# Second-phase data movement: a permuted row order for the expert outputs and the final store, contiguous landing buffers, an earlier combining schedule, and a finer load of group 1's down weights

A Trainium2 kernel in raw Bass, reviewed for correctness before it was run.

## The reference

~~~python
import numpy as np
import jax
import jax.numpy as jnp
def _softmax(x, axis=-1):
    return jax.nn.softmax(x, axis=axis)
def _gelu(x):
    return jax.nn.gelu(x, approximate=True)
def _silu(x):
    return jax.nn.silu(x)
def _sigmoid(x):
    return jax.nn.sigmoid(x)
def _layernorm(x, axis=-1, eps=1e-05):
    m = jnp.mean(x, axis=axis, keepdims=True)
    v = jnp.var(x, axis=axis, keepdims=True)
    return (x - m) / jnp.sqrt(v + eps)
def _scatter_add(tgt, idx, src, axis=0):
    return tgt.at[idx].add(src)
def _segment_sum(src, seg, n):
    return jax.ops.segment_sum(src, seg, n)
kernel_name = 'mk_seq_postln_d1_jaxref_r4_fa05a4'
def setup_inputs(seed: int=0):
    np.random.seed(seed)
    _w = jnp.asarray
    def _L0_attn_setup():
        import jax, jax.numpy as jnp
        import numpy as np
        D_MODEL = 256
        NHEAD = 16
        HEAD_DIM = D_MODEL // NHEAD
        def _rope(x, sin, cos):
            half = x.shape[-1] // 2
            x1, x2 = (x[..., :half], x[..., half:])
            rotated = jnp.concatenate([-x2, x1], axis=-1)
            return x * cos + rotated * sin
        key = jax.random.key(seed)
        ks = jax.random.split(key, 9)
        s = 0.02
        x = jax.random.normal(ks[0], (2, 512, D_MODEL), dtype=jnp.float32)
        Wq = jax.random.normal(ks[1], (D_MODEL, D_MODEL), dtype=jnp.float32) * s
        bq = jnp.zeros((D_MODEL,), jnp.float32)
        Wk = jax.random.normal(ks[2], (D_MODEL, D_MODEL), dtype=jnp.float32) * s
        bk = jnp.zeros((D_MODEL,), jnp.float32)
        Wv = jax.random.normal(ks[3], (D_MODEL, D_MODEL), dtype=jnp.float32) * s
        bv = jnp.zeros((D_MODEL,), jnp.float32)
        Wo = jax.random.normal(ks[4], (D_MODEL, D_MODEL), dtype=jnp.float32) * s
        bo = jnp.zeros((D_MODEL,), jnp.float32)
        return {'x': x, 'Wq': Wq, 'bq': bq, 'Wk': Wk, 'bk': bk, 'Wv': Wv, 'bv': bv, 'Wo': Wo, 'bo': bo}
    _L0_attn_in = _L0_attn_setup()
    def _L0_ffn_setup():
        import jax, jax.numpy as jnp
        from jax import lax
        import numpy as np
        D_MODEL = 256
        HIDDEN = 128
        N_EXPERTS = 32
        TOP_K = 2
        B, S = (1, 1024)
        def _moe_group(x2, router_w, wg, wu, wd, top_k):
            T = x2.shape[0]
            n_experts = router_w.shape[1]
            logits = x2 @ router_w
            scores = jax.nn.softmax(logits, axis=-1)
            expert_weights, expert_indices = lax.top_k(scores, top_k)
            flat_e = expert_indices.reshape(-1)
            flat_w = expert_weights.reshape(-1)
            flat_t = jnp.repeat(jnp.arange(T), top_k)
            order = jnp.argsort(flat_e)
            tok = flat_t[order]
            xs = x2[tok]
            group_sizes = jnp.bincount(flat_e, length=n_experts).astype(jnp.int32)
            gate = lax.ragged_dot(xs, wg, group_sizes)
            up = lax.ragged_dot(xs, wu, group_sizes)
            ys = lax.ragged_dot(jax.nn.silu(gate) * up, wd, group_sizes)
            ys = ys * flat_w[order][:, None]
            return jnp.zeros_like(x2).at[tok].add(ys)
        key = jax.random.key(seed)
        ks = jax.random.split(key, 9)
        w = lambda k, shape: jax.random.normal(k, shape, dtype=jnp.float32) * 0.02
        return {'x': jax.random.normal(ks[0], (B, S, D_MODEL), dtype=jnp.float32), 'router_w0': w(ks[1], (D_MODEL, N_EXPERTS)), 'wg0': w(ks[2], (N_EXPERTS, D_MODEL, HIDDEN)), 'wu0': w(ks[3], (N_EXPERTS, D_MODEL, HIDDEN)), 'wd0': w(ks[4], (N_EXPERTS, HIDDEN, D_MODEL)), 'router_w1': w(ks[5], (D_MODEL, N_EXPERTS)), 'wg1': w(ks[6], (N_EXPERTS, D_MODEL, HIDDEN)), 'wu1': w(ks[7], (N_EXPERTS, D_MODEL, HIDDEN)), 'wd1': w(ks[8], (N_EXPERTS, HIDDEN, D_MODEL))}
    _L0_ffn_in = _L0_ffn_setup()
    _d = {'L0_attn_x': _L0_attn_in['x'], 'L0_attn_Wq': _L0_attn_in['Wq'], 'L0_attn_bq': _L0_attn_in['bq'], 'L0_attn_Wk': _L0_attn_in['Wk'], 'L0_attn_bk': _L0_attn_in['bk'], 'L0_attn_Wv': _L0_attn_in['Wv'], 'L0_attn_bv': _L0_attn_in['bv'], 'L0_attn_Wo': _L0_attn_in['Wo'], 'L0_attn_bo': _L0_attn_in['bo'], 'L0_ffn_router_w0': _L0_ffn_in['router_w0'], 'L0_ffn_wg0': _L0_ffn_in['wg0'], 'L0_ffn_wu0': _L0_ffn_in['wu0'], 'L0_ffn_wd0': _L0_ffn_in['wd0'], 'L0_ffn_router_w1': _L0_ffn_in['router_w1'], 'L0_ffn_wg1': _L0_ffn_in['wg1'], 'L0_ffn_wu1': _L0_ffn_in['wu1'], 'L0_ffn_wd1': _L0_ffn_in['wd1']}
    _x0 = _d['L0_attn_x']
    _d['L0_attn_x'] = jax.random.normal(jax.random.fold_in(jax.random.key(seed), 1), (8, 1024, 256), dtype=_x0.dtype)
    del _x0
    return _d
def reference(L0_attn_x, L0_attn_Wq, L0_attn_bq, L0_attn_Wk, L0_attn_bk, L0_attn_Wv, L0_attn_bv, L0_attn_Wo, L0_attn_bo, L0_ffn_router_w0, L0_ffn_wg0, L0_ffn_wu0, L0_ffn_wd0, L0_ffn_router_w1, L0_ffn_wg1, L0_ffn_wu1, L0_ffn_wd1):
    def _L0_attn_ref(x, Wq, bq, Wk, bk, Wv, bv, Wo, bo):
        import jax, jax.numpy as jnp
        import numpy as np
        D_MODEL = 256
        NHEAD = 16
        HEAD_DIM = D_MODEL // NHEAD
        def _rope(x, sin, cos):
            half = x.shape[-1] // 2
            x1, x2 = (x[..., :half], x[..., half:])
            rotated = jnp.concatenate([-x2, x1], axis=-1)
            return x * cos + rotated * sin
        B, L, D = x.shape
        H, Dh = (NHEAD, HEAD_DIM)
        q = (x @ Wq.T + bq).reshape(B, L, H, Dh)
        k = (x @ Wk.T + bk).reshape(B, L, H, Dh)
        v = (x @ Wv.T + bv).reshape(B, L, H, Dh)
        inv_freq = 1.0 / 10000.0 ** (jnp.arange(0, Dh, 2, dtype=jnp.float32) / Dh)
        t = jnp.arange(L, dtype=jnp.float32)
        freqs = jnp.einsum('i,j->ij', t, inv_freq)
        emb = jnp.concatenate([freqs, freqs], axis=-1)
        cos = jnp.cos(emb)[None, :, None, :]
        sin = jnp.sin(emb)[None, :, None, :]
        q = _rope(q, sin, cos)
        k = _rope(k, sin, cos)
        scores = jnp.einsum('bqhd,bkhd->bhqk', q, k) / jnp.sqrt(jnp.float32(Dh))
        attn = jax.nn.softmax(scores, axis=-1)
        out = jnp.einsum('bhqk,bkhd->bqhd', attn, v).reshape(B, L, D)
        return out @ Wo.T + bo
    def _L0_ffn_ref(x, router_w0, wg0, wu0, wd0, router_w1, wg1, wu1, wd1):
        import jax, jax.numpy as jnp
        from jax import lax
        import numpy as np
        D_MODEL = 256
        HIDDEN = 128
        N_EXPERTS = 32
        TOP_K = 2
        B, S = (1, 1024)
        def _moe_group(x2, router_w, wg, wu, wd, top_k):
            T = x2.shape[0]
            n_experts = router_w.shape[1]
            logits = x2 @ router_w
            scores = jax.nn.softmax(logits, axis=-1)
            expert_weights, expert_indices = lax.top_k(scores, top_k)
            flat_e = expert_indices.reshape(-1)
            flat_w = expert_weights.reshape(-1)
            flat_t = jnp.repeat(jnp.arange(T), top_k)
            order = jnp.argsort(flat_e)
            tok = flat_t[order]
            xs = x2[tok]
            group_sizes = jnp.bincount(flat_e, length=n_experts).astype(jnp.int32)
            gate = lax.ragged_dot(xs, wg, group_sizes)
            up = lax.ragged_dot(xs, wu, group_sizes)
            ys = lax.ragged_dot(jax.nn.silu(gate) * up, wd, group_sizes)
            ys = ys * flat_w[order][:, None]
            return jnp.zeros_like(x2).at[tok].add(ys)
        b, s, d = x.shape
        x2 = x.reshape(-1, d)
        out0 = _moe_group(x2, router_w0, wg0, wu0, wd0, TOP_K)
        out1 = _moe_group(x2, router_w1, wg1, wu1, wd1, TOP_K)
        out = (out0 * TOP_K + out1 * TOP_K) / (TOP_K + TOP_K)
        return out.reshape(b, s, d)
    x = L0_attn_x
    x = _layernorm(x + _L0_attn_ref(x, L0_attn_Wq, L0_attn_bq, L0_attn_Wk, L0_attn_bk, L0_attn_Wv, L0_attn_bv, L0_attn_Wo, L0_attn_bo), axis=-1)
    x = _layernorm(x + _L0_ffn_ref(x, L0_ffn_router_w0, L0_ffn_wg0, L0_ffn_wu0, L0_ffn_wd0, L0_ffn_router_w1, L0_ffn_wg1, L0_ffn_wu1, L0_ffn_wd1), axis=-1)
    return x
_drawn_inputs = setup_inputs
def setup_inputs(seed=0):
    import zlib
    import numpy as np
    out = dict(_drawn_inputs(seed))
    spreads = {'L0_attn_bq': (0.0, 0.8),
     'L0_attn_bk': (0.0, 0.8),
     'L0_attn_bv': (0.0, 0.1),
     'L0_attn_bo': (0.0, 0.1)}
    factors = {'L0_attn_Wq': 8.0,
     'L0_attn_Wk': 8.0,
     'L0_attn_Wv': 8.0,
     'L0_ffn_router_w0': 8.0,
     'L0_ffn_wg0': 8.0,
     'L0_ffn_wu0': 8.0,
     'L0_ffn_wd0': 8.0,
     'L0_ffn_router_w1': 8.0,
     'L0_ffn_wg1': 8.0,
     'L0_ffn_wu1': 8.0,
     'L0_ffn_wd1': 8.0}
    for name, (base, spread) in spreads.items():
        noise = np.random.default_rng([zlib.crc32(name.encode()), seed]).standard_normal(out[name].shape)
        drawn = base * np.exp(spread * noise) if base else spread * noise
        out[name] = jnp.asarray(drawn.astype(out[name].dtype))
    for name, factor in factors.items():
        out[name] = (out[name] * factor).astype(out[name].dtype)
    return out
~~~

## The kernel before

This version passed the check below.

Parts that the change does not touch are left out, as marked.

~~~python
import numpy as np
import math
import concourse.bass as bass
from concourse import mybir
from contextlib import ExitStack
F32, BF16, I32, U32 = mybir.dt.float32, mybir.dt.bfloat16, mybir.dt.int32, mybir.dt.uint32
F32R = mybir.dt.float32r
ALU, ACT, AX = mybir.AluOpType, mybir.ActivationFunctionType, mybir.AxisListType
P = 128
L, D, H, DH = 1024, 256, 16, 16
DC = D // P
G = 4
HALF = 512
KC = L // P
UPB = H // G
STEPS = (L // HALF) * KC
SPB = UPB * STEPS
LEAD = STEPS + 6
NPART, NTERM = 2, 3
Q_RUNS, K_RUNS = ((0, 0, 1), (1, 0, 2)), ((0, 0, 2), (2, 0, 1))
ROWS = NTERM * DH
XROWS = ROWS + NPART
SIDE = P // 2
PAIRS_U = G // 2
STACK_DMAS = 2 * (len(Q_RUNS) + len(K_RUNS))
FIRST_STACK_DMAS = 2 * NTERM * G
FIRST_X, FIRST_Y = 16 * 3, 16 * 2
NSTK = 3
NBR, NAR, NPR = 3, 2, 3
VW = DH + 1
PV_LAG = 2
TOP12 = -4096
EPS = 1e-5
NE, HID, NG, TOPK = 32, 128, 2, 2
RSQRT_SEED = 0x5F3759DF
def n_tiles(tokens):
    return (tokens * TOPK + NE * (P - 1)) // P
def n_early(tokens):
    return -(-((tokens - L) * TOPK - NE * (P - 1)) // P)
def n_covered(b):
    return ((b + 1) * L * TOPK + NE * (P - 1)) // P
def const_layout(nb):
# ... lines 43 to 47 left out
SBUF_FROM, SBUF_TO = 16512, 229344
WCHUNK = 8
# ... lines 50 to 55 left out
def schedule(nb):
    b_jobs, a_jobs = {}, {}
    put = lambda jobs, t, *job: jobs.setdefault(t, []).append(job)
    for b in range(nb):
# ... lines 60 to 71 left out
        for i in range(KC):
            put(a_jobs, at["O"] + i, "O", b, i)
        for i in range(KC // 2):
            put(b_jobs, at["T"] + i // at["rate"], "T", b, i)
            put(a_jobs, at["L"] + i // at["rate"], "L", b, i)
        put(a_jobs, at["R"], "R", b)
    put(a_jobs, chain_at(nb, nb - 2)["E"], "E")
    return b_jobs, a_jobs
def chain_at(nb, b):
# ... lines 81 to 87 left out
                  rank_sums=50, choices=52, table=53, E=55)
        rate = 2
    return dict({name: end + t for name, t in at.items()}, rate=rate)
def list_at(nb, b, t):
    if b < nb - 3:
        return SPB * (b + 2) + (27 if t < KC - 2 else 38) + LISTS * t, 1
    if b == nb - 3:
        return SPB * (b + 2) + 26 + LISTS * t // 2, 2
    return SPB * (b + 1) + 54 + t, 2
BLANK = 4
TAG = 1 + 2
ROW = D + TAG
NSET = 5
SPILL = 3 * P
LISTS = NG * TOPK
QUARTERS = 4
QUARTER = L // QUARTERS
HEADS, LONE_HEADS = (0, 2, 1, 3), (0, 1, 2, 3)
MAX_STEPS, NORM_STEPS, TOP_STEPS, ROUTE_STEPS, RANK_STEPS = 2, 2 * KC + 13, 2 * KC * NG + 2, 8, 11
SPLIT_STEPS = 8
SPILL_STEPS = 5
LAST_RANK_STEPS = 13
NXG, NXT, NY, NBK = 10, 3, 6, 4
NSP = 2 * NY
DEN_AT, NORM_AT, O_AT, SCALE_AT, T_AT, L_AT, TOP_AT, R_AT = 2, 10, 15, 26, 27, 31, 36, 44
OWNER_AT, LIST_AT, MARK_AT, STAGE_AT, W1_AT = (58, 68), (51, 84), 41, 33, 84
FIRST_AT, LAST_AT, ADD_LAG = 9, 7, 4
AHEAD = 8
NGU, HT_LAG, DOWN_LAG = 3, 2, 3
TWO_Y = OWNER_AT[1] + 4
# ... lines 118 to 121 left out
def list_rows(nb):
    return NE * region(nb) + 2 * SPILL
def scatter_rows(pool, source, g, kk, index, dram):
    return pool.indirect_dma_start(dram["rows"][g], bass.IndirectOffsetOnAxis(ap=index, axis=0), source, None)
def program(nc, nb, dram, cols, width):
# ... lines 127 to 134 left out
    TT = nb * KC
    NT = n_tiles(tokens)
    N = NG * NT
    EARLY = n_early(tokens)
# ... lines 139 to 155 left out
    with ExitStack() as ctx:
        ps = lambda name, shape: ctx.enter_context(nc.psum_tensor(name, shape, F32))
        sem = lambda name: ctx.enter_context(nc.semaphore(name))
# ... lines 159 to 178 left out
        WGU, WD, WE = NE * DC * 2 * HID, D, NE // WCHUNK
# ... lines 180 to 352 left out
        def choose(pool, b):
# ... lines 354 to 363 left out
            for kk in range(TOPK):
                pool.tensor_copy(keep["expert"][:, kk, :, half], by(top_idx[:, :, kk])).then_inc(s_route, 1)
            pool.wait_ge(s_route, at + 5)
            pool.tensor_tensor(weight(1), by(exps[:, n * NE:]), weight(0), ALU.mult).then_inc(s_route, 1)
        def rank_sums(pool, b):
# ... lines 369 to 375 left out
            pool.tensor_tensor(get(totals[:, :]), get(totals[:, :]),
                              keep["counts"][:, b, :, :].unsqueeze(3).to_broadcast([P, NG, NE, KC]), ALU.add).then_inc(s_rank, 1)
            pool.wait_ge(s_rank, at + 4)
            pool.tensor_tensor(keep["counts"][:, b + 1, :, :], keep["counts"][:, b, :, :],
# ... lines 380 to 397 left out
        def spread_inverse(eng, b, heads):
# ... lines 399 to 401 left out
            for h in heads:
                lo = h % (P // DH) * DH
                eng.dma_start(o_den[lo:lo + DH, h * DH // P, :],
                              dram["inv"][b, h:h + 1, :].to_broadcast([DH, L])).then_inc(s_den, 16)
        def first_part(eng, which, part):
            stk = (q_stack, k_stack)[which][0]
# ... lines 408 to 417 left out
        def attention_sync(sp):
# ... lines 419 to 478 left out
            def blank(i):
# ... lines 480 to 483 left out
                if at == 0:
                    spill = dram["rows"][g][NE * region(nb):, :].rearrange("(e r) w -> r e w", e=2)
                    sp.dma_start(spill[0:P], blank_row[:, :].unsqueeze(1).to_broadcast([P, 2, ROW])).then_inc(s_blank, 16)
                sp.dma_start(rows[0:P, at:at + BLANK, :], blank_row[:, :].unsqueeze(1).to_broadcast([P, BLANK, ROW])
                             ).then_inc(s_blank, 16)
# ... lines 489 to 565 left out
        def attention_gpsimd(pool):
# ... lines 567 to 579 left out
            for _, name, args in pool_order:
# ... lines 581 to 598 left out
                elif name == "list":
# ... lines 600 to 609 left out
                    for n, (g, kk) in enumerate((g, kk) for g in range(NG if b < nb - 2 else 1) for kk in range(TOPK)):
                        pool.wait_ge(s_pv, min(step - 1 + n // rate, n_steps))
                        scatter_rows(pool, rows[:, kk, :], g, kk, listed[:, kk, g, at:at + 1], dram).then_inc(s_list[t % 2], 16)
        def attention_scalar(act):
            filled = [0]
# ... lines 615 to 647 left out
            for t in range(first, steps_end):
                if t == k_step(0, 0) + 1:
                    first_stack()
                for k in range(2):
                    if 0 <= t < n_steps:
                        for j in heads_of(t)[2 * k:2 * k + 2]:
# ... lines 654 to 656 left out
                            act.activation(probs[t % NPR][:, j, :], src[:, :], ACT.Exp,
                                           scale=float(DH) ** -0.5).then_inc(s_bdrain, 1)
                    n = t - PV_LAG
                    if k == 0 and 0 <= n < n_steps and n % KC == KC - 1:
# ... lines 661 to 685 left out
        def attention_tensor(pe):
# ... lines 687 to 728 left out
            def maxima_rows(u):
# ... lines 730 to 733 left out
                pe.transpose(out[0:G * KC * NPART, 0:P], max_parts[:, :, :, :].rearrange("p s i n -> p (s i n)"),
                             con("ident")).then_inc(s_bfill, 1)
            def project_out(b, i):
                out = a_tile()
# ... lines 738 to 758 left out
            def early_owners():
                out = a_tile()
                pe.wait_ge(s_owner, 1)
                pe.transpose(out[0:2, 0, 0:P], early_owner[:, :], con("ident")).then_inc(s_afill, 1)
            def score_t(t, j):
                u, s = divmod(t, STEPS)
# ... lines 765 to 800 left out
            for t in range(first, steps_end):
                if t == 0:
                    pe.wait_ge(s_set, NSET)
                ta = t + LEAD
                in_a, in_b = 0 <= ta < n_steps, 0 <= t < n_steps
# ... lines 806 to 835 left out
        def attention_vector(vec):
# ... lines 837 to 890 left out
            def top2(b):
# ... lines 892 to 901 left out
                vec.tensor_tensor(shifted[:, 0:n * NE].rearrange("p (a e) -> p a e", e=NE), logits[:, :, :],
                                  top_val[:, :, 0:1].to_broadcast([P, n, NE]), ALU.subtract).then_inc(s_top, 1)
                yield 6
                vec.tensor_tensor(shifted[:, n * NE:], top_val[:, :, 1], top_val[:, :, 0], ALU.subtract).then_inc(s_top, 1)
# ... lines 906 to 952 left out
            for b in range(nb):
# ... lines 954 to 957 left out
                if b < nb - 1:
                    at = chain_at(nb, b)
                    chores += [(end + 8, 1, recip(b)), (at["norm"], 2, norm(b)), (at["top2"], 3, top2(b)), (at["route"], 4, route(b)),
                               (at["marks"], 4, marks(b)), (at["ranks"], 5, ranks(b)), (at["choices"], 6, ranks_of_choices(b))]
            chores.append((chain_at(nb, nb - 2)["table"], 7, early_table()))
            def between(t):
                held = [name for name, *_ in b_jobs.get(t, []) + a_jobs.get(t, [])]
# ... lines 965 to 972 left out
                while True:
                    ready = [x for x in chores if x[0] <= t and (room > 0 or x[1] == 0)]
                    if not ready:
                        break
                    chore = min(ready, key=lambda x: (x[1] != 0, x[0]))
                    cost = next(chore[2], None)
                    if cost is None:
                        chores.remove(chore)
                    else:
                        room -= cost
            vec.wait_ge(s_par, 16 * 7)
            vec.memset(keep["counts"][:, 0, :, :], float(P)).then_inc(s_set, 1)
            for kk in range(TOPK):
                vec.tensor_scalar(keep["tag"][:, kk, :, 0], con("iota")[:, 0:nb * KC], float(TOPK * P), con("spots")[:, kk:kk + 1],
                                  ALU.mult, ALU.add).then_inc(s_set, 1)
            vec.tensor_copy(tri_bf[:, :], tri).then_inc(s_set, 1)
            vec.tensor_copy(scan_bf[:, :].rearrange("p (n t) -> p n t", t=KC),
                            con("scan").unsqueeze(1).to_broadcast([P, NG * NE, KC])).then_inc(s_set, 1)
            vec.wait_ge(s_set, NSET)
            for which in range(2):
                rotate(vec, 0, 0, which)
                upper(vec, 0, 0, which)
            for which in range(2):
                lower(vec, 0, 0, which)
            for t in range(first, steps_end):
                ta = t + LEAD
                if 0 <= ta < n_steps:
                    u, i = divmod(ta, STEPS)
                    if i == 0 and u >= 2:
                        vec.wait_ge(s_max, MAX_STEPS * (u - 1))
                    for k in range(2):
# ... lines 1004 to 1024 left out
        y_rows = [sb(f"y_rows{i}", [P, D]) for i in range(NY)]
        back = [sb(f"back{i}", [P, TOPK, ROW]) for i in range(NBK)]
        more = Region(o_feat_at, o_feat_at + 16 * L)
        back += [more.tensor(f"back{i}", [P, TOPK, ROW]) for i in range(NBK, 2 * NBK)]
        spare = sb("spare", [P, 2, NG, P])
        owner_row = [sb(f"owner_row{g}", [4, P], I32) for g in range(NG)]
        stats2, mean_var2 = sb("stats2", [P, 2, KC, 6]), sb("mean_var2", [P, 2, KC, 2])
        rstd2, half_var2, newton2, shift2 = (sb(n, [P, 2, KC]) for n in ("rstd2", "half_var2", "newton2", "shift2"))
        spot = [sb(f"spot{i}", [P, 1], I32) for i in range(NSP)]
        weights0, weights1 = Region(w0_at, w1_at), Region(w1_at, t_at)
        w_gu = [weights0.tensor("w_gu0", [P, WGU]), weights1.tensor("w_gu1", [P, WGU])]
        w_d = weights0.tensor("w_d", [P, (NE + WE) * WD])
        down_at = lambda g: (WE if g == 0 else 0) * WD
        acc = w_gu[0][:, :].rearrange("p (t d) -> p t d", d=D)
        pair_of = lambda x: x.rearrange("p (k d) -> p k d", k=TOPK)
        ring = [b[:, :, 0:D] for b in back[0:NBK]] + [pair_of(w_d[:, (NE * WD + i * TOPK * D):(NE * WD + (i + 1) * TOPK * D)]) for i in range(2)]
        at_end = [pair_of(w_gu[1][:, i * TOPK * D:(i + 1) * TOPK * D]) for i in range(KC)]
        cut_room = Region(w1_at, w1_at + 16 * L)
        ones = cut_room.tensor("ones", [P, P])
        cuts_in = [cut_room.tensor(f"cuts_in{h}", [P, P]) for h in range(2)]
        spare_at = cut_room.tensor("spare_at", [P, 2])
        def table_room(room, S, halves):
            return dict(whole=room("whole", [P, S], I32), bounds=room("bounds", [P, NE + S]), ones=room("table_ones", [P, S]),
                        width=room("width", [P, S]), ends=room("ends", [P, S]), off=room("off", [P, S]),
                        below=room("below", [P, halves, S]), picked=room("picked", [P, halves, S]),
                        **{name: room("table_" + name, [P, halves, NE]) for name in ("mine", "part")},
                        **{name: room("table_" + name, [P, halves]) for name in ("ids", "seg", "base", "first", "held", "moved")})
        early_room = Region(totals_at, totals_at + 16 * HALF)
# ... lines 1053 to 1058 left out
        def owner_table(vec, g, early):
# ... lines 1060 to 1065 left out
            part = k["part"][:, :, :]
            each = lambda x, n: x.unsqueeze(1).to_broadcast([P, halves, n])
            of_tile = lambda x, n: x.unsqueeze(2).to_broadcast([P, halves, n])
            expert = early_owner[:, 0:1] if early else owner_of[g][:, 0, :]
            row = early_owner[:, 1:2] if early else owner_of[g][:, 1, :]
# ... lines 1071 to 1125 left out
            if not early:
# ... lines 1127 to 1135 left out
                yield
                step(vec.scalar_tensor_tensor(moved, held, float(region(nb)), moved, ALU.is_gt, ALU.mult))
                yield
                step(vec.tensor_tensor(again_of[g][:, :], first, held, ALU.subtract))
                yield
                step(vec.tensor_tensor(first, held, moved, ALU.add))
                yield
            step(vec.scalar_tensor_tensor(row, expert, float(region(nb)), first, ALU.mult, ALU.add))
            yield
            vec.tensor_scalar(row, row, float(-P), None, ALU.add).then_inc(s_owner if early else s_cuts, 1)
            yield
        ps_x = [ps_a[0][:, i, :].rearrange("p (c q) -> p c q", q=P) for i in range(2)]
        ps_g = [ps_a[1][:, 0, :], ps_a[1][:, 1, :], ps_b[2]]
        ps_h, ps_y, ps_id = ps_b[0], [ps_b[1], ps_o], ps_o
        y_bank = lambda m: ps_y[m % 2 if m >= TWO_Y else 0]
        c_no, c_jobs = {}, {}
        for job, slot in ([(("O", i), O_AT + i) for i in range(KC)] + [(("T", i), T_AT + i) for i in range(KC // 2)]
                          + [(("L", i), L_AT + i) for i in range(KC // 2)] + [(("R", i), R_AT + i) for i in range(2)]
                          + [((name, g), OWNER_AT[g] + i) for g in range(NG) for i, name in ((0, "W"), (2, "C"))]):
            assert slot not in c_jobs and slot >= max(c_jobs, default=0)
            c_no[job] = len(c_no)
            c_jobs[slot] = job
        assert OWNER_AT[0] + 2 < EARLY - NXG
        uses = []
        for t in range(TT):
            b, i = divmod(t, KC)
            uses.append((NT + FIRST_AT + 2 * t, 0, t))
            uses.append((NT + n_covered(b) + LAST_AT + (2 if b < nb - 2 else 1) * i, 1, t))
        uses.sort()
        use_no = {(which, t): n for n, (_, which, t) in enumerate(uses)}
        assert all(use_no[0, t] < use_no[1, t] for t in range(TT))
        in_ring = [n for n, (_, which, t) in enumerate(uses) if not (which and t >= TT - KC)]
        place_of = {n: i for i, n in enumerate(in_ring)}
        added = lambda n: sum(TOPK if which else 1 for _, which, _ in uses[:n + 1])
        s_use = [sem(f"ring_in{i}") for i in range(len(ring))]
        s_end = [sem(f"end_in{i}") for i in range(KC)]
        use_full = {}
        full = [0] * len(ring)
        for n in in_ring:
            full[place_of[n] % len(ring)] += 16
            use_full[n] = full[place_of[n] % len(ring)]
        s_w0, s_d0 = sem("w_gu0_in"), sem("w_d0_in")
        s_w1, s_d1 = [sem(f"w_gu1_in{c}") for c in range(WCHUNK)], [sem(f"w_d1_in{c}") for c in range(WCHUNK)]
        s_cuts = sem("cuts_step")
        s_x = [sem(f"x_rows_in{i}") for i in range(NXG)]
        s_tx, s_xc = sem("x_transposed"), sem("x_cols_made")
        s_gu, s_silu, s_hid = sem("gate_up_done"), sem("gate_made"), sem("hidden_made")
        s_ht, s_htc, s_down, s_yr = sem("hidden_transposed"), sem("hidden_t_made"), sem("down_done"), sem("y_rows_made")
        s_placed = [sem(f"y_placed{i}") for i in range(NY)]
        s_again, s_remarked = [sem(f"stage_again{i}") for i in range(2 * NBK)], sem("stage_remarked")
        s_listed = [sem(f"stage_listed{i}") for i in range(2 * NBK)]
        s_cfill, s_cdrain = sem("chain_filled"), sem("chain_drained")
        s_add, s_norm2, s_stat = sem("row_added"), sem("norm2_step"), sem("row_statistics")
        s_scales, s_fin, s_out = sem("scales_ready"), sem("normalised"), sem("out_written")
        SLOTS = out_at(nb - 1) + 1
        HT_FROM = NT + FIRST_AT
        last_order = [*range(NBK, KC), *range(NBK)]
        relist = [(1, nb - 2, t) for t in range(KC)] + [(g, nb - 1, t) for g in range(NG) for t in last_order]
        staged_at = [t if b == nb - 1 else t % NBK for _, b, t in relist]
        use_of_place = [staged_at[:m + 1].count(staged_at[m]) for m in range(len(relist))]
        def attention_over(eng):
            eng.wait_ge(s_pv, n_steps)
            eng.wait_ge(s_ocp, 2 * n_units)
            eng.wait_ge(s_bdrain, nb_all)
            eng.wait_ge(s_adrain, na_all)
        def load_gate_up(sp, g, c):
            w = WE * DC * 2 * HID
            sp.dma_start(w_gu[g][:, c * w:(c + 1) * w],
                         dram[f"w_gu{g}"][:, c * WE:(c + 1) * WE].rearrange("p e c s h -> p (e c s h)")).then_inc(s_w1[c] if g else s_w0, 16)
        def load_down(sp, g, c):
            at = down_at(g) + c * WE * WD
            sp.dma_start(w_d[:, at:at + WE * WD],
                         dram[f"w_d{g}"][:, c * WE:(c + 1) * WE].rearrange("p e d -> p (e d)")).then_inc(s_d1[c] if g else s_d0, 16)
        def placed(eng, n):
            eng.wait_ge(s_placed[n % NY], 16 * (n // NY + 1))
        def stored(eng, n):
            for i in range(NY):
                placed(eng, n - i)
        def list_used(eng, m):
            eng.wait_ge(s_listed[staged_at[m]], 16 * TOPK * use_of_place[m])
        def all_listed(eng, n):
            for m in range(max(0, n - KC), n):
                list_used(eng, m)
        def owner_at(n):
            if n < EARLY:
                return early_row, 0, 1, n
            g, i = divmod(n, NT)
            return owner_row[g], i // P, 2 + i // P, i % P
        def owners_known(eng, n):
            if n == 0:
                eng.wait_ge(s_adrain, na_all)
            elif n == EARLY:
                eng.wait_ge(s_cdrain, c_no["W", 0] + 1)
            elif n == NT:
                eng.wait_ge(s_cdrain, c_no["W", 1] + 1)
        def load_rows(sp, n):
            g = n // NT
            owners_known(sp, n)
            if n == 0:
# ... lines 1235 to 1252 left out
        def finish_sync(sp):
# ... lines 1254 to 1283 left out
                        sp.wait_ge(s_x1, 16 * nb)
                    load_stage(m)
            def weights():
                for i, c in enumerate((0, 1, 4, 5, 6, 7, 2, 3)):
                    yield W1_AT + 6 * i
                    if i == 0:
                        sp.wait_ge(s_cdrain, len(c_no))
                        load_down(sp, 1, 0)
                    if c == 2:
                        all_listed(sp, 3 * KC - NBK)
                    load_gate_up(sp, 1, c)
                for c in range(1, WCHUNK):
                    yield NT + DOWN_LAG + c
                    if c == 1:
                        sp.wait_ge(s_down, NT)
                    load_down(sp, 1, c)
            def combined():
                for n, (slot, which, t) in enumerate(uses):
                    yield slot
                    if n == 0:
                        sp.wait_ge(s_gu, NT)
                        stored(sp, NT - 1)
                    if which == 0:
                        rows = dram["y"][0]
                    else:
                        rows = dram["y"][1]
                        if t % KC == 0:
                            stored(sp, NT + n_covered(t // KC) - 1)
                    rows = rows[t * P * TOPK:(t + 1) * P * TOPK, :].rearrange("(p k) d -> p k d", k=TOPK)
                    if n in place_of:
                        r = place_of[n] % len(ring)
                        if place_of[n] >= len(ring):
                            sp.wait_ge(s_add, added(in_ring[place_of[n] - len(ring)]))
                        sp.dma_start(ring[r], rows).then_inc(s_use[r], 16)
                    else:
                        if t % KC == 0:
                            sp.wait_ge(s_gu, N)
                        sp.dma_start(at_end[t % KC], rows).then_inc(s_end[t % KC], 16)
            def written():
                for b in range(nb):
                    yield out_at(b)
                    sp.wait_ge(s_fin, KC * (b + 1))
                    sp.dma_start(dram["out"][b].rearrange("(t p) d -> p t d", p=P),
                                 acc[:, b * KC:(b + 1) * KC, :]).then_inc(s_out, 16)
            going = [paced(x()) for x in (chain, stages, weights, combined, written)]
            for n in range(2, SLOTS + AHEAD):
                if n < N:
                    load_rows(sp, n)
                for run in going:
                    run(n - AHEAD)
            sp.wait_ge(s_out, 16 * nb)
        def finish_gpsimd(pool):
            def place_y(n):
                pool.wait_ge(s_yr, n + 1)
                pool.indirect_dma_start(dram["y"][n // NT],
                                        bass.IndirectOffsetOnAxis(ap=spot[n % NSP][:, :], axis=0),
                                        y_rows[n % NY][:, :], None).then_inc(s_placed[n % NY], 16)
            def mark(m):
                g, b, t = relist[m]
                n, i = b * KC + t, staged_at[m]
                pool.wait_ge(s_again[i], 16 * use_of_place[m])
                pool.tensor_copy(back[i][:, :, D:ROW], keep["tag"][:, :, n, :]).then_inc(s_remarked, 1)
            def scatter(m, kk):
                g, b, t = relist[m]
                half, i = b % 2 * KC + t, staged_at[m]
                scatter_rows(pool, back[i][:, kk, :], g, kk, listed[:, kk, g, half:half + 1], dram).then_inc(s_listed[i], 16)
            def listing():
                for m in range(KC):
# ... lines 1352 to 1379 left out
        def finish_scalar(act):
# ... lines 1381 to 1393 left out
            def rows_out(m):
                act.wait_ge(s_down, m + 1)
                if m == NT:
                    act.wait_ge(s_yr, NT)
                if m >= NY:
                    placed(act, m - NY)
# ... lines 1400 to 1449 left out
        def finish_tensor(pe):
            b = nb - 1
            def transpose_x(n):
# ... lines 1453 to 1457 left out
                for dc in range(DC):
                    ins = pe.transpose(ps_x[n % 2][:, dc, :], x_rows[n % NXG][:, dc * P:(dc + 1) * P], con("ident"))
                ins.then_inc(s_tx, 1)
            def gate_up(n, e):
                g, i = divmod(n, NT)
                if n == 0:
                    pe.wait_ge(s_w0, 16 * WCHUNK)
                elif g == 1 and i < NE and i % WE == 0:
                    pe.wait_ge(s_w1[i // WE], 16)
                pe.wait_ge(s_xc, n + 1)
                if n >= NGU:
# ... lines 1469 to 1471 left out
                                    w_gu[g][:, bass.ds(e * (DC * 2 * HID) + dc * 2 * HID, 2 * HID)],
                                    start=dc == 0, stop=dc == DC - 1)
                ins.then_inc(s_gu, 1)
            def transpose_h(n):
                pe.wait_ge(s_hid, n + 1)
                if n > 0:
                    pe.wait_ge(s_htc, n)
                pe.transpose(ps_h[:, 0:P], hidden[n % NGU][:, :], con("ident")).then_inc(s_ht, 1)
            def down(n, e):
                g, i = divmod(n, NT)
                if n == 0:
                    pe.wait_ge(s_d0, 16 * WCHUNK)
                elif g == 1 and i < NE and i % WE == 0:
                    pe.wait_ge(s_d1[i // WE], 16)
                pe.wait_ge(s_htc, n + 1)
                if n == TWO_Y + 1:
                    pe.wait_ge(s_cdrain, len(c_no))
                elif n > 0:
                    pe.wait_ge(s_yr, n if n <= TWO_Y else n - 1)
                pe.matmul(y_bank(n)[:, 0:D], hidden_t[n % 2][:, :], w_d[:, bass.ds(e * D + down_at(g), D)],
                          start=True, stop=True).then_inc(s_down, 1)
            def project_out(i):
                pe.wait_ge(s_norm2, 2 * DC)
                for c in range(DC):
                    ins = pe.matmul(ps_id[:, 0:D], o_feat[b % 2][:, c, i * P:(i + 1) * P], w_o[:, c, :],
                                    start=c == 0, stop=c == DC - 1)
                ins.then_inc(s_cfill, 1)
            def transpose_x1(i):
                pe.wait_ge(s_scaled, KC * b + 2 * (i + 1))
                for a in range(2):
                    for dc in range(DC):
                        at = (a * DC + dc) * P
                        ins = pe.transpose(ps_id[:, at:at + P], y[:, 2 * i + a, dc * P:(dc + 1) * P], con("ident"))
                ins.then_inc(s_cfill, 1)
            def route(i):
# ... lines 1507 to 1511 left out
            def count(i):
                pe.wait_ge(s_route, ROUTE_STEPS * nb)
                for kk in range(TOPK):
                    ins = pe.matmul(ps_id[:, :], (ones_bf, tri_bf)[i][:, :], hot[kk][:, :, :, :].rearrange("p g t e -> p (g t e)"),
                                    start=kk == 0, stop=kk == TOPK - 1)
                ins.then_inc(s_cfill, 1)
            def owners(g):
                pe.wait_ge(s_cuts, 3 * g + 1)
                pe.transpose(ps_id[0:4, 0:P], owner_of[g][:, :, :].rearrange("p w h -> p (w h)"), con("ident")).then_inc(s_cfill, 1)
            def cuts(g):
                pe.wait_ge(s_cuts, 3 * g + 3)
# ... lines 1523 to 1562 left out
        def finish_vector(vec):
# ... lines 1564 to 1598 left out
            def chain():
# ... lines 1600 to 1636 left out
                vec.tensor_tensor(shifted[:, 0:n_log * NE].rearrange("p (a e) -> p a e", e=NE), logits[:, :, :],
                                  top_val[:, :, 0:1].to_broadcast([P, n_log, NE]), ALU.subtract).then_inc(s_top, 1)
                vec.tensor_tensor(shifted[:, n_log * NE:], top_val[:, :, 1], top_val[:, :, 0], ALU.subtract).then_inc(s_top, 1)
                for i in range(n_log):
# ... lines 1641 to 1672 left out
                vec.tensor_tensor(get(totals[:, :]), get(totals[:, :]),
                                  keep["counts"][:, b, :, :].unsqueeze(3).to_broadcast([P, NG, NE, KC]), ALU.add).then_inc(s_rank, 1)
                vec.tensor_tensor(keep["counts"][:, nb, :, :], keep["counts"][:, b, :, :],
                                  get(incl[:, :])[:, :, :, KC - 1], ALU.add).then_inc(s_rank, 1)
# ... lines 1677 to 1686 left out
                vec.wait_ge(s_spill, 2)
                vec.tensor_tensor(move[:, :, :], number, spilling[:, :].unsqueeze(2).to_broadcast([P, NG, NE]), ALU.is_equal).then_inc(s_spill, 1)
                vec.wait_ge(s_spill, 3)
                vec.tensor_scalar(move[:, :, :], move[:, :, :], float(SPILL), float((NE + 1) * region(nb) - home(nb)), ALU.mult, ALU.add).then_inc(s_spill, 1)
                vec.wait_ge(s_spill, 4)
                vec.scalar_tensor_tensor(move[:, :, :], number, float(-region(nb)), move[:, :, :], ALU.mult, ALU.add).then_inc(s_spill, 1)
                yield R_AT + 4
                vec.wait_ge(s_spill, SPILL_STEPS)
                vec.wait_ge(s_rank, at + 5)
                vec.tensor_scalar(far, rr, float(region(nb)), None, ALU.is_ge).then_inc(s_rank, 1)
                vec.wait_ge(s_rank, at + 6)
                vec.tensor_tensor(far, far, keep["spill"][:, :, :].unsqueeze(2).to_broadcast([P, NG, KC, NE]),
# ... lines 1699 to 1719 left out
                for g in range(NG):
# ... lines 1721 to 1727 left out
                    for h in range(2):
                        vec.tensor_scalar(cuts_in[h][:, :], con("ident"), again_of[g][:, h:h + 1], None, ALU.mult).then_inc(s_cuts, 1)
                        vec.tensor_scalar(spare_at[:, h:h + 1], con("pid"), float(tokens * TOPK + h * P * P), None, ALU.add).then_inc(s_table, 1)
                    table_steps[0] += 2
                    vec.wait_ge(s_table, table_steps[0])
# ... lines 1733 to 1767 left out
            def combined():
                for n, (slot, which, t) in enumerate(uses):
# ... lines 1770 to 1781 left out
                    for kk in range(TOPK):
                        if kk:
                            vec.wait_ge(s_add, added(n) - TOPK + kk)
                        vec.tensor_tensor(acc[:, t, :], rows[:, kk, :], acc[:, t, :], ALU.add).then_inc(s_add, 1)
                    vec.wait_ge(s_add, added(n))
                    vec.bn_stats(stats2[:, t // KC % 2, t % KC, :], acc[:, t, :]).then_inc(s_stat, 1)
# ... lines 1788 to 1834 left out
def inverse_root(vec, s_done, at, var, rstd, half_var, scratch):
# ... lines 1836 to 1840 left out
    vec.wait_ge(s_done, at + 2)
    vec.tensor_scalar(rstd[:, :].bitcast(I32), rstd[:, :].bitcast(I32), -1.0, float(RSQRT_SEED), ALU.mult, ALU.add).then_inc(s_done, 1)
    yield 1
    for i in range(3):
# ... lines 1845 to 1853 left out
def tables(nb):
    cols, width = const_layout(nb)
    out = np.zeros((P, width), np.float32)
    trig = np.zeros((P, 2, L), np.float32)
    put = lambda name, v: out.__setitem__((slice(None), slice(cols[name][0], cols[name][0] + cols[name][1])), v)
    inv_freq = (np.float32(1.0) / np.float32(10000.0) ** (np.arange(0, DH, 2, dtype=np.float32) / np.float32(DH))).astype(np.float32)
    angle = (np.arange(L, dtype=np.float32)[:, None] * inv_freq[None, :]).astype(np.float32).T
    dim = np.arange(P) // (P // DH)
    trig[:, 0] = np.cos(angle)[dim % (DH // 2)]
    trig[:, 1] = (np.sin(angle)[dim % (DH // 2)] * np.where(dim < DH // 2, np.float32(-1), np.float32(1))[:, None])
    put("ident", np.eye(P, dtype=np.float32))
    put("iota", np.arange(cols["iota"][1], dtype=np.float32)[None, :])
    put("scan", (np.arange(KC) != 0).astype(np.float32)[None, :])
    put("pid", np.arange(P, dtype=np.float32)[:, None])
    put("spots", (np.arange(P)[:, None] * TOPK + np.arange(TOPK)[None, :]).astype(np.float32))
    return out, trig
def host_arrays(inp, nb):
    x = np.ascontiguousarray(inp["attn_x"][:nb])
    by_dim = np.arange(D).reshape(DC, P // DH, DH).transpose(0, 2, 1).reshape(D)
    chunks = lambda w: np.ascontiguousarray(w.reshape(DC, P, -1).transpose(1, 0, 2))
    out = {
        "x_t": np.ascontiguousarray(x.transpose(0, 2, 1).reshape(nb, DC, P, L).transpose(0, 2, 1, 3)),
        "x": np.ascontiguousarray(x.reshape(nb, KC, P, D).transpose(0, 2, 1, 3)),
        "w_q": chunks(inp["attn_Wq"].T[:, by_dim]),
        "w_k": chunks(inp["attn_Wk"].T[:, by_dim]),
        "w_v": chunks(inp["attn_Wv"].T),
        "w_o": chunks(inp["attn_Wo"].T),
        "bias": np.ascontiguousarray(np.stack([inp["attn_bq"][by_dim], inp["attn_bk"][by_dim], inp["attn_bv"]])
                                     .reshape(3, DC, P).transpose(2, 0, 1)),
        "bo_row": np.ascontiguousarray(np.broadcast_to(inp["attn_bo"][None, :], (P, D))),
        "router": chunks(np.concatenate([inp["ffn_router_w0"], inp["ffn_router_w1"]], axis=1)),
    }
    out["consts"], out["trig"] = tables(nb)
    out["tri"] = np.triu(np.ones((P, P), np.float32), 1)
    by_chunk = lambda w: w.reshape(NE, DC, P, HID).transpose(2, 0, 1, 3)
    for g in range(NG):
        out[f"w_gu{g}"] = np.ascontiguousarray(np.stack([by_chunk(inp[f"ffn_wg{g}"]), by_chunk(inp[f"ffn_wu{g}"])], axis=3))
        out[f"w_d{g}"] = np.ascontiguousarray(inp[f"ffn_wd{g}"].transpose(1, 0, 2))
    return out
def build(nc, nb, a):
# ... lines 1894 to 1896 left out
    dram["parts"] = nc.dram_tensor("parts_dram", [nb * DC, 2, NPART, P, L], F32, kind="Internal").ap()
    dram["den"] = nc.dram_tensor("den_dram", [nb, H, L], F32, kind="Internal").ap()
    dram["inv"] = nc.dram_tensor("inv_dram", [nb, H, L], F32, kind="Internal").ap()
    dram["x1"] = nc.dram_tensor("x1_dram", [tokens, D], F32, kind="Internal").ap()
    dram["rows"] = [nc.dram_tensor(f"rows_dram{g}", [list_rows(nb), ROW], F32, kind="Internal").ap() for g in range(NG)]
    dram["y"] = [nc.dram_tensor(f"y_dram{g}", [tokens * TOPK + n_tiles(tokens) * P, D], F32, kind="Internal").ap() for g in range(NG)]
    program(nc, nb, dram, cols, width)
def kernel(**inputs):
# ... lines 1905 to 1909 left out
    args = {name: nc.dram_tensor(name, v.shape, mybir.dt.from_np(v.dtype), kind="ExternalInput").ap()
            for name, v in arrays.items()}
    args["out"] = nc.dram_tensor("out", (nb, L, D), F32, kind="ExternalOutput").ap()
# ... lines 1913 to 1915 left out
~~~

## The change

The y-row positions carried in `keep["tag"]` are permuted inside each batch so that `acc` holds token `p * KC + t` at partition p, tile t. The final store then writes one contiguous run per partition. The ring buffers in `back` become contiguous 512-element rows, so each combining load lands in one run per partition. Group 0's outputs are added one tile per slot while nothing competes with them. Group 1's second chunk of down weights is requested two slots earlier and arrives expert by expert, so the first tiles that need it wait less.

~~~diff
--- before.py
+++ after.py
@@ -96,9 +96,9 @@
     return SPB * (b + 1) + 54 + t, 2
 BLANK = 4
 TAG = 1 + 2
 ROW = D + TAG
-NSET = 5
+NSET = 7
 SPILL = 3 * P
 LISTS = NG * TOPK
 QUARTERS = 4
 QUARTER = L // QUARTERS
@@ -981,14 +981,19 @@
                     else:
                         room -= cost
             vec.wait_ge(s_par, 16 * 7)
             vec.memset(keep["counts"][:, 0, :, :], float(P)).then_inc(s_set, 1)
+            by_batch = [keep["tag"][:, kk, :, 0].rearrange("p (b t) -> p b t", t=KC) for kk in range(TOPK)]
             for kk in range(TOPK):
-                vec.tensor_scalar(keep["tag"][:, kk, :, 0], con("iota")[:, 0:nb * KC], float(TOPK * P), con("spots")[:, kk:kk + 1],
-                                  ALU.mult, ALU.add).then_inc(s_set, 1)
+                vec.tensor_scalar(by_batch[kk], con("iota")[:, 0:nb].unsqueeze(2).to_broadcast([P, nb, KC]), float(TOPK * L),
+                                  con("spots")[:, kk:kk + 1], ALU.mult, ALU.add).then_inc(s_set, 1)
             vec.tensor_copy(tri_bf[:, :], tri).then_inc(s_set, 1)
             vec.tensor_copy(scan_bf[:, :].rearrange("p (n t) -> p n t", t=KC),
                             con("scan").unsqueeze(1).to_broadcast([P, NG * NE, KC])).then_inc(s_set, 1)
+            vec.wait_ge(s_set, NSET - TOPK)
+            for kk in range(TOPK):
+                vec.scalar_tensor_tensor(by_batch[kk], con("iota")[:, 0:KC].unsqueeze(1).to_broadcast([P, nb, KC]), float(TOPK * P // KC),
+                                         by_batch[kk], ALU.mult, ALU.add).then_inc(s_set, 1)
             vec.wait_ge(s_set, NSET)
             for which in range(2):
                 rotate(vec, 0, 0, which)
                 upper(vec, 0, 0, which)
@@ -1036,9 +1041,9 @@
         w_d = weights0.tensor("w_d", [P, (NE + WE) * WD])
         down_at = lambda g: (WE if g == 0 else 0) * WD
         acc = w_gu[0][:, :].rearrange("p (t d) -> p t d", d=D)
         pair_of = lambda x: x.rearrange("p (k d) -> p k d", k=TOPK)
-        ring = [b[:, :, 0:D] for b in back[0:NBK]] + [pair_of(w_d[:, (NE * WD + i * TOPK * D):(NE * WD + (i + 1) * TOPK * D)]) for i in range(2)]
+        ring = [pair_of(b[:, :, :].rearrange("p k w -> p (k w)")[:, 0:TOPK * D]) for b in back[0:NBK]] + [pair_of(w_d[:, (NE * WD + i * TOPK * D):(NE * WD + (i + 1) * TOPK * D)]) for i in range(2)]
         at_end = [pair_of(w_gu[1][:, i * TOPK * D:(i + 1) * TOPK * D]) for i in range(KC)]
         cut_room = Region(w1_at, w1_at + 16 * L)
         ones = cut_room.tensor("ones", [P, P])
         cuts_in = [cut_room.tensor(f"cuts_in{h}", [P, P]) for h in range(2)]
@@ -1156,11 +1161,12 @@
             c_no[job] = len(c_no)
             c_jobs[slot] = job
         assert OWNER_AT[0] + 2 < EARLY - NXG
         uses = []
+        ALONE = n_covered(0) + LAST_AT - FIRST_AT
         for t in range(TT):
             b, i = divmod(t, KC)
-            uses.append((NT + FIRST_AT + 2 * t, 0, t))
+            uses.append((NT + FIRST_AT + (t if t < ALONE else 2 * t - ALONE), 0, t))
             uses.append((NT + n_covered(b) + LAST_AT + (2 if b < nb - 2 else 1) * i, 1, t))
         uses.sort()
         use_no = {(which, t): n for n, (_, which, t) in enumerate(uses)}
         assert all(use_no[0, t] < use_no[1, t] for t in range(TT))
@@ -1175,8 +1181,9 @@
             full[place_of[n] % len(ring)] += 16
             use_full[n] = full[place_of[n] % len(ring)]
         s_w0, s_d0 = sem("w_gu0_in"), sem("w_d0_in")
         s_w1, s_d1 = [sem(f"w_gu1_in{c}") for c in range(WCHUNK)], [sem(f"w_d1_in{c}") for c in range(WCHUNK)]
+        s_second = [sem(f"w_d1_in_1_{j}") for j in range(WE)]
         s_cuts = sem("cuts_step")
         s_x = [sem(f"x_rows_in{i}") for i in range(NXG)]
         s_tx, s_xc = sem("x_transposed"), sem("x_cols_made")
         s_gu, s_silu, s_hid = sem("gate_up_done"), sem("gate_made"), sem("hidden_made")
@@ -1205,8 +1212,11 @@
         def load_down(sp, g, c):
             at = down_at(g) + c * WE * WD
             sp.dma_start(w_d[:, at:at + WE * WD],
                          dram[f"w_d{g}"][:, c * WE:(c + 1) * WE].rearrange("p e d -> p (e d)")).then_inc(s_d1[c] if g else s_d0, 16)
+        def load_expert_down(sp, e):
+            at = down_at(1) + e * WD
+            sp.dma_start(w_d[:, at:at + WD], dram["w_d1"][:, e]).then_inc(s_second[e - WE], 16)
         def placed(eng, n):
             eng.wait_ge(s_placed[n % NY], 16 * (n // NY + 1))
         def stored(eng, n):
             for i in range(NY):
@@ -1292,12 +1302,15 @@
                     if c == 2:
                         all_listed(sp, 3 * KC - NBK)
                     load_gate_up(sp, 1, c)
                 for c in range(1, WCHUNK):
-                    yield NT + DOWN_LAG + c
+                    yield NT + DOWN_LAG - 2 + c
                     if c == 1:
                         sp.wait_ge(s_down, NT)
-                    load_down(sp, 1, c)
+                        for j in range(WE):
+                            load_expert_down(sp, WE + j)
+                    else:
+                        load_down(sp, 1, c)
             def combined():
                 for n, (slot, which, t) in enumerate(uses):
                     yield slot
                     if n == 0:
@@ -1322,9 +1335,9 @@
             def written():
                 for b in range(nb):
                     yield out_at(b)
                     sp.wait_ge(s_fin, KC * (b + 1))
-                    sp.dma_start(dram["out"][b].rearrange("(t p) d -> p t d", p=P),
+                    sp.dma_start(dram["out"][b].rearrange("(p t) d -> p t d", p=P),
                                  acc[:, b * KC:(b + 1) * KC, :]).then_inc(s_out, 16)
             going = [paced(x()) for x in (chain, stages, weights, combined, written)]
             for n in range(2, SLOTS + AHEAD):
                 if n < N:
@@ -1480,8 +1493,10 @@
             def down(n, e):
                 g, i = divmod(n, NT)
                 if n == 0:
                     pe.wait_ge(s_d0, 16 * WCHUNK)
+                elif g == 1 and i // WE == 1:
+                    pe.wait_ge(s_second[i - WE], 16)
                 elif g == 1 and i < NE and i % WE == 0:
                     pe.wait_ge(s_d1[i // WE], 16)
                 pe.wait_ge(s_htc, n + 1)
                 if n == TWO_Y + 1:
@@ -1864,9 +1879,10 @@
     put("ident", np.eye(P, dtype=np.float32))
     put("iota", np.arange(cols["iota"][1], dtype=np.float32)[None, :])
     put("scan", (np.arange(KC) != 0).astype(np.float32)[None, :])
     put("pid", np.arange(P, dtype=np.float32)[:, None])
-    put("spots", (np.arange(P)[:, None] * TOPK + np.arange(TOPK)[None, :]).astype(np.float32))
+    put("spots", (np.arange(P)[:, None] % KC * (P * TOPK) + np.arange(P)[:, None] // KC * TOPK
+                  + np.arange(TOPK)[None, :]).astype(np.float32))
     return out, trig
 def host_arrays(inp, nb):
     x = np.ascontiguousarray(inp["attn_x"][:nb])
     by_dim = np.arange(D).reshape(DC, P // DH, DH).transpose(0, 2, 1).reshape(D)
~~~

## The check

The check is the build for the chip, then a run in the instruction-level simulator with its race detector on. The run must end, and the outputs must be finite and agree with the reference within bounds. The ways it can end:

A. it passes
B. a data race: two accesses to the same memory (SBUF, PSUM or DRAM) that nothing orders, a PSUM bank conflict among them
C. a semaphore race: a wait that different increments can meet, or an increment or clear that is not ordered with a wait and can change what the wait sees
D. deadlock or hang: instructions wait on each other for ever, whether the build finds the cycle, the simulator stops, or the run times out
E. NaN or inf turns up in an output or on the way
F. wrong values: finite, but they differ from the reference by more than the check allows
G. a read of memory that was never written or still holds another tile's data, or an access out of bounds
H. the build refuses the kernel: no space, an operand or instruction that the hardware rules do not allow, or a check of the builder such as low-precision accumulation
I. the chip stops the program with an error

## The review, before the run

**Row permutation.** This is the largest risk to values.
- The new tag is `b*2048 + (p%8)*256 + (p//8)*2 + kk + 32*i`. The factors are `TOPK * L` = 2048 and `TOPK * P // KC` = 32.
- Combining reads rows `t*256 + p'*2 + kk`, so t' = p%8 and p' = 16i + p//8.
- Then 8p' + t' = 128i + p, the token's index in its batch. The store's `"(p t) d -> p t d"` expects exactly this.
- The map is one-to-one inside a batch, so every y row is still written.
- Group 1 reads are gated per batch by `stored(sp, NT + n_covered(t // KC) - 1)`. A permutation inside a batch does not weaken that.
- The residual must follow the same order. No x1 load feeds `acc`: the use counts are 1 for group 0 and 2 for group 1, which are the three sums of four y rows. The residual therefore appears to travel in the y rows, though that line is not shown.

**Setup semaphore.** Increments are memset 1, tag 2, `tri_bf` 1, `scan_bf` 1, then tag 2, for 7 in total = `NSET`. The wait at `NSET - TOPK` = 5 covers the first write of `by_batch` before the in-place `scalar_tensor_tensor`. All seven visible increments are on Vector. The VectorE skill page says the pipeline drain does not make a same-engine read-after-write safe; this wait does. Values stay below 2^24, so fp32 is exact.

**Ring views.** A `back` tile has 518 elements per partition; the new view takes 0..511.
- It now overwrites the tag columns 256..258 of the first row.
- Those are written by `mark` and read by the list scatter, which also reads columns 0:D.
- Any order that protected the old view against the scatter protects these columns too.
- `mark` has to precede the scatter that reads its output.
- DMA destination and Vector reads use the same `[P, 2, 256]` view, so nothing unwritten is read.

**Down weights.** `WE` = 4 and `down_at(1)` = 0, so expert 4+j lands at column `(4+j)*256`, the place chunk 1 had.
- The old contents belong to group 0, and `sp.wait_ge(s_down, NT)` still comes first.
- Each `s_second[j]` gets 16 once and is waited at 16 by tile i = 4+j.
- This is finer than the chunk wait, so tile i must not use an expert above i inside the chunk. `counts` starts at P for every expert, which points to one initial tile per expert in order.
- `s_d1[1]` now has no increment. Its only visible wait is bypassed by the earlier `elif`.
- Chunks 2..7 keep their pair of increment and wait.

**Progress of sync.** With nb = 8, NT = 159 and AHEAD = 8. The chunk-1 wait is now reached at sync index NT+10, after x rows up to NT+10 are requested. `down(NT-1)` is due about slot NT+2, so it needs nothing issued later. `down(NT+4)`, which needs `s_second[0]`, comes at about slot NT+7. No cycle appears.

**Combining schedule.** `n_covered(0)` = 47, so ALONE = 45.
- Group 0 uses fall at NT+9..NT+53 one per slot, then NT+54, 56, ... up to NT+90.
- Group 1 starts at NT+54 in steps of 2, so pairs now share a slot where they used to alternate.
- Density never exceeds one use per slot on average. The ring has 6 places.
- The tightest reuse visible is the first group 1 use at 54 against the use at 49, five slots apart. Sync is then at index 62, well after that add is due.
- `use_full`, `added` and `use_no` are all computed from the sorted list, so waits and increments move together.
- `use_no[0,t] < use_no[1,t]` holds: t=0 gives 9 against 54, t=63 gives 90 against 173.

**Build.** The broadcasts and splits match forms used elsewhere. No SBUF is added, only four semaphores.

**Least trust.** The shared slots in `uses` rely on the hidden `paced` helper running every job that is due. If it ran only one job per slot at equality, the generators would stall.

Chances: A 0.86, B 0.03, C 0.01, D 0.04, E 0.01, F 0.03, G 0.01, H 0.01, I 0.00.

Forecast: A.

## The result

The version passed the check. It also gave the right result on a Trainium2 chip.

## An earlier try

An earlier version of this change failed with a semaphore race:

~~~text
SemaphoreRace: PE (I-39070) waits for semaphore $164 w_d1_in1 >= 16, which can be met by SP (I-4237) (incremented it to 16) and also by SP (I-4240) (incremented it to 64): on hardware the wait may pass after either.
~~~

From that version to this one:

~~~diff
--- before.py
+++ after.py
@@ -1176,18 +1176,19 @@
         s_use = [sem(f"ring_in{i}") for i in range(len(ring))]
         s_end = [sem(f"end_in{i}") for i in range(KC)]
         use_full = {}
         full = [0] * len(ring)
         for n in in_ring:
             full[place_of[n] % len(ring)] += 16
             use_full[n] = full[place_of[n] % len(ring)]
         s_w0, s_d0 = sem("w_gu0_in"), sem("w_d0_in")
         s_w1, s_d1 = [sem(f"w_gu1_in{c}") for c in range(WCHUNK)], [sem(f"w_d1_in{c}") for c in range(WCHUNK)]
+        s_second = [sem(f"w_d1_in_1_{j}") for j in range(WE)]
         s_cuts = sem("cuts_step")
         s_x = [sem(f"x_rows_in{i}") for i in range(NXG)]
         s_tx, s_xc = sem("x_transposed"), sem("x_cols_made")
         s_gu, s_silu, s_hid = sem("gate_up_done"), sem("gate_made"), sem("hidden_made")
         s_ht, s_htc, s_down, s_yr = sem("hidden_transposed"), sem("hidden_t_made"), sem("down_done"), sem("y_rows_made")
         s_placed = [sem(f"y_placed{i}") for i in range(NY)]
         s_again, s_remarked = [sem(f"stage_again{i}") for i in range(2 * NBK)], sem("stage_remarked")
         s_listed = [sem(f"stage_listed{i}") for i in range(2 * NBK)]
         s_cfill, s_cdrain = sem("chain_filled"), sem("chain_drained")
@@ -1208,19 +1209,19 @@
             w = WE * DC * 2 * HID
             sp.dma_start(w_gu[g][:, c * w:(c + 1) * w],
                          dram[f"w_gu{g}"][:, c * WE:(c + 1) * WE].rearrange("p e c s h -> p (e c s h)")).then_inc(s_w1[c] if g else s_w0, 16)
         def load_down(sp, g, c):
             at = down_at(g) + c * WE * WD
             sp.dma_start(w_d[:, at:at + WE * WD],
                          dram[f"w_d{g}"][:, c * WE:(c + 1) * WE].rearrange("p e d -> p (e d)")).then_inc(s_d1[c] if g else s_d0, 16)
         def load_expert_down(sp, e):
             at = down_at(1) + e * WD
-            sp.dma_start(w_d[:, at:at + WD], dram["w_d1"][:, e]).then_inc(s_d1[e // WE], 16)
+            sp.dma_start(w_d[:, at:at + WD], dram["w_d1"][:, e]).then_inc(s_second[e - WE], 16)
         def placed(eng, n):
             eng.wait_ge(s_placed[n % NY], 16 * (n // NY + 1))
         def stored(eng, n):
             for i in range(NY):
                 placed(eng, n - i)
         def list_used(eng, m):
             eng.wait_ge(s_listed[staged_at[m]], 16 * TOPK * use_of_place[m])
         def all_listed(eng, n):
             for m in range(max(0, n - KC), n):
@@ -1488,19 +1489,19 @@
                 pe.wait_ge(s_hid, n + 1)
                 if n > 0:
                     pe.wait_ge(s_htc, n)
                 pe.transpose(ps_h[:, 0:P], hidden[n % NGU][:, :], con("ident")).then_inc(s_ht, 1)
             def down(n, e):
                 g, i = divmod(n, NT)
                 if n == 0:
                     pe.wait_ge(s_d0, 16 * WCHUNK)
                 elif g == 1 and i // WE == 1:
-                    pe.wait_ge(s_d1[1], 16 * (i - WE + 1))
+                    pe.wait_ge(s_second[i - WE], 16)
                 elif g == 1 and i < NE and i % WE == 0:
                     pe.wait_ge(s_d1[i // WE], 16)
                 pe.wait_ge(s_htc, n + 1)
                 if n == TWO_Y + 1:
                     pe.wait_ge(s_cdrain, len(c_no))
                 elif n > 0:
                     pe.wait_ge(s_yr, n if n <= TWO_Y else n - 1)
                 pe.matmul(y_bank(n)[:, 0:D], hidden_t[n % 2][:, :], w_d[:, bass.ds(e * D + down_at(g), D)],
                           start=True, stop=True).then_inc(s_down, 1)
~~~

## Which parts matter

Each of these was run through the same check:

- the change without its part at lines 985 to 991 (from `for kk in range(TOPK):`) of the kernel before: deadlocked ("DeadlockException: Deadlock detected! / simulate(): machine quiescent with 13 timeline(s) still parked — deadlock: /   core 0 I-19949: parked on DeviceAcquire { device: Engine { engine: PE, component: WAIT_STAGE }, role: OTHER, parts: DeviceParts { mask: 65535, mode: 0 } }")
- the change without its part at lines 1296 to 1326 (from `yield NT + DOWN_LAG + c`) of the kernel before: deadlocked ("DeadlockException: Deadlock detected! / simulate(): machine quiescent with 5 timeline(s) still parked — deadlock: /   core 0 I-18017: parked on SemWait { wait: SyncWait { sync_type: semaphore, id: 193, ant_name: Some("down_done"), wait_mode: sem_ge_imm, wait_value: Some(164), wait_reg: None }, receive_overhead_ns: 4 }")

## Why

**Expert loads and their semaphores.** The earlier try decides this place. There, all four `load_expert_down` transfers raised `s_d1[1]`, and PE waited for `16 * (i - WE + 1)`. For i = 4 that is 16, while the four DMAs bring the semaphore to 16, 32, 48 and 64. The tool reported that the wait "can be met by SP (I-4237) (incremented it to 16) and also by SP (I-4240) (incremented it to 64)". The Trainium skill's page "DMA: Bandwidth & Descriptors" says why a prefix count is unsafe: several engines finish a DMA independently, so increments from two in-flight DMAs can fill one count.

In this version each transfer has its own semaphore, `s_second[e - WE]`. It gets 16 once and is waited at 16 once, by `pe.wait_ge(s_second[i - WE], 16)`. A shared semaphore is still used for `s_d0`, where the wait is the whole total, `16 * WCHUNK`.

**Both ends of that change must move together.** The run without lines 1296 to 1326 shows it. The load then raises `s_d1[1]`, and nothing raises `s_second`. In `down`, the wait on `s_second[i - WE]` stands before the matmul that increments `s_down`. NT = (16384 + 4064) // 128 = 159, so group 1's tile i = 4 is n = 163. Its matmul is the one that would bring `s_down` to 164, the value in the message ("down_done", 164). `rows_out` waits `act.wait_ge(s_down, m + 1)`, which is 164 for m = 163. That waiter needs PE, and PE needs a load signal that never comes.

**Overwriting group 0's weights.** Group 1's chunk 1 lands where group 0's first four experts stood. The load is requested two slots earlier, but `sp.wait_ge(s_down, NT)` still precedes it. The wait is reached only after `load_rows` up to NT + 10, so the group 0 work it awaits needs nothing issued later by sync.

**Setup count.** Increments are 1 + 2 + 1 + 1 + 2 = 7 = `NSET`. Without lines 985 to 991 only five remain. Vector's five increments stand before its `vec.wait_ge(s_set, NSET)`, and PE has the same wait at t = 0. Neither can see a seventh increment, and that run deadlocked. The message names a PE wait stage; Vector's own wait is inferred from the code. The in-place second pass on `by_batch` is ordered by `vec.wait_ge(s_set, NSET - TOPK)`.

**Row permutation.** The tag is `b*2048 + (p%8)*256 + (16i + p//8)*2 + kk`. Combining therefore reads token 128i + p at partition 16i + p//8, tile p%8, and 8·(16i + p//8) + p%8 = 128i + p. The store `"(p t) d -> p t d"` inverts exactly that. The largest tag is 16383, exact in fp32. Keeping the old store alone would permute the output rows (not run). The permutation stays inside a batch, so the per-batch `stored` gates still cover every row read.

**Ring and schedule.** The contiguous ring view now covers the first row's tag columns, but stays inside the same `back` tile. `use_full` and `added` are derived from the sorted `uses`, so waits follow the new order.

**Not settled.** No part-left-out run isolates the store, the ring view or `ALONE`. The finer weight wait needs tile i in 4..7 to use no expert above i, and the owner-table lines that ensure it are left out.

## On a chip

The chip gave the right result, but nothing shown says how often it was run. By the Trainium skill's page "DMA: Bandwidth & Descriptors", engines finish independently, so for the four expert loads safety under other completion orders rests on the one-semaphore-per-transfer waits in the code. No timing of either version is shown.

## The review in hindsight

The forecast was right. The step that decided it was "Each `s_second[j]` gets 16 once and is waited at 16 by tile i = 4+j", together with noticing that `s_d1[1]` is left with no increment and that its visible wait is bypassed. That is exactly the point on which the earlier try failed. The review did not say why four separate semaphores are needed, but its count closes the place.

The setup count of 7 and the algebra of the permutation were also worked out. The first left-out run confirms that the count matters; the final pass agrees with the algebra.

One step was looser than its wording: the ring reuse at slot 54 was called "well after that add is due" without counting `ADD_LAG = 4`, whose use is in lines left out. `load_rows` at index NT + 62 and ten x buffers suggest only that row NT + 52 has been consumed. The wait on `s_add` keeps the data safe whichever comes first, so no fault followed.

## What to carry to other kernels

When one DMA is split into several, give each its own semaphore if a consumer waits for one of them; while transfers that share a semaphore can be in flight together, a count below their full total does not say which of them has landed. When the semaphore a consumer waits on changes, or a setup count is raised, count the increments on the other side: both left-out runs hung because only one side had moved. When rows are permuted, follow one index from the scatter through the reader to the final store and check that the maps cancel.
